# A change to a kernel

A Trainium2 kernel in raw Bass. Each change is traced through the code before it is run; then its result is given, and at the end why.

## The inputs

From the reference program:

~~~python
kernel_name = 'mk_prb_d1_jaxref_r8_3e673c'
~~~

The reference program's inputs, by name, type and shape:

~~~text
L0_attn_x: float32 [8, 512, 128]
L0_attn_ln_g: float32 [128]
L0_attn_ln_b: float32 [128]
L0_attn_combine_w: float32 [128, 256]
L0_attn_combine_b: float32 [128]
L0_attn_f_in_w: float32 [512, 128]
L0_attn_f_conv_w: float32 [256, 4]
L0_attn_f_conv_b: float32 [256]
L0_attn_f_x_w: float32 [40, 256]
L0_attn_f_dt_w: float32 [256, 8]
L0_attn_f_dt_b: float32 [256]
L0_attn_f_A_log: float32 [256, 16]
L0_attn_f_D: float32 [256]
L0_attn_f_out_w: float32 [128, 256]
L0_attn_b_in_w: float32 [512, 128]
L0_attn_b_conv_w: float32 [256, 4]
L0_attn_b_conv_b: float32 [256]
L0_attn_b_x_w: float32 [40, 256]
L0_attn_b_dt_w: float32 [256, 8]
L0_attn_b_dt_b: float32 [256]
L0_attn_b_A_log: float32 [256, 16]
L0_attn_b_D: float32 [256]
L0_attn_b_out_w: float32 [128, 256]
L0_ffn_router_w: float32 [8, 128]
L0_ffn_gate_w: float32 [8, 352, 128]
L0_ffn_up_w: float32 [8, 352, 128]
L0_ffn_down_w: float32 [8, 128, 352]
~~~

## The kernel

This version passes the check below. Parts that the changes do not touch are left out, as marked.

~~~python
import concourse.bass as bass
from concourse import mybir
from contextlib import ExitStack
F32 = mybir.dt.float32
I32 = mybir.dt.int32
U32 = mybir.dt.uint32
ALU = mybir.AluOpType
ACT = mybir.ActivationFunctionType
AX_X = mybir.AxisListType.X
P = 128
NB, L, H = 8, 512, 128
KB = L // P
NBLK = NB * KB
DI, DS, DR, NTAP = 256, 16, 8, 4
NDBC = DR + 2 * DS
G, DD = 4, 32
R = DS // G
J = DI // DD
RH = 2
NSTEP = J * R // RH
UNITS = 2 * NB
E, IF, IFP = 8, 352, 384
NCH = IFP // P
NTILE = NBLK + E - 1
EPS = 1e-5
LAST = UNITS * NSTEP
NP = 3
# ... lines 28 to 41 stand in the diff
    return [b for b in range(1, NB) if NSTEP * 2 * b + k == m]
def ln_step(c, part):
    if c == 0:
        return (0, 0, 0, 1, 2)[part]
    return (0, 1, 3, 4, 5)[part] if c == 1 else 2 + 4 * (c - 2) + (0, 4, 6, 7, 8)[part]
def norms(m, part):
# ... lines 48 to 54 stand in the diff
def gather_step(b):
    return G0 + 4 * b if b >= NB - LATE else max(G0 + 4 * b, NSTEP * (2 * b + 2) + 10)
def gathers(m, k):
    return [b for b in range(NB) if gather_step(b) + k == m]
def late_step(b):
    return NSTEP * (2 * b + 2) + (7 if b < NB - 1 else 1)
# ... lines 61 to 69 stand in the diff
    return m + 1 - sum(x <= m for x in C_ON_DVE)
def c_on_dve(m):
    return sum(x <= m for x in C_ON_DVE)
def mamba_moe_kernel(nc, x, in_wT, conv_wT, x_wT, dt_wT, A_log, out_w, comb_wT, comb_b,
                     col_vectors, router_wT, gate_up, down, consts, out):
    ctx = ExitStack()
    with ctx:
        def sb(name, shape, dt=F32):
            return ctx.enter_context(nc.sbuf_tensor(name, shape, dt))
        def sem(name):
            return ctx.enter_context(nc.semaphore(name))
        def sems(name, n):
            return [sem(f"{name}{i}") for i in range(n)]
# ... lines 83 to 85 left out
        base_d = dram("base_scratch", (NBLK * P, H))
        attn_d = dram("attn_scratch", (NBLK * P, H))
        sorted_d = dram("sorted_tokens", (NTILE * P, H))
        ffn_d = dram("sorted_ffn", (NTILE * P, H))
        dbc_d = dram("dbc_scratch", (2, NDBC, L))
        def by_batch(t, b):
            return t.rearrange("(b k p) h -> b p k h", b=NB, p=P)[b]
        cst = sb("cst", [P, C_END])
        ones = sb("ones", [P, P])
        neg_half = sb("neg_half", [P, 2 * KB])
# ... lines 96 to 102 stand in the diff
        rw = sb("rw", [P, E])
        comb_bias = sb("comb_bias", [1, H])
        xn = sb("xn", [P, KB, H])
        xn2 = sb("xn2", [P, KB, H])
        stats = sb("stats", [P, KB, 6])
        moments = sb("moments", [P, NB, KB, 2])
        rstd = sb("rstd", [P, NB, 2, KB])
        shift = sb("shift", [P, NB, 2, KB])
        xnT = sb("xnT", [P, L])
        xpad = sb("xpad", [P, 2, L + 6])
# ... lines 113 to 119 stand in the diff
        B_rep = sb("B_rep", [P, 2, R, L])
        C_rep = sb("C_rep", [P, 2, R, L])
        dA = sb("dA", [P, NA, R * L + 1])
        hs = sb("hs", [P, NH, RH * L])
# ... lines 124 to 134 stand in the diff
        xin = attn_in
        logits = sb("logits", [P, NBLK, E])
        pos_u = sb("pos_u", [P, NBLK], U32)
        ej_i = sb("ej_i", [P, NTILE], I32)
        small = sb("small", [P, 64])
        def bank(name):
            return ctx.enter_context(nc.psum_tensor(name, [P, 512], F32))
        Y, F, M = bank("y"), bank("front"), bank("moe")
        in_b = ctx.enter_context(nc.psum_tensor("in_b", [P, R + 1, L], F32))
        ident = cst[:, C_ID:C_ID + P]
        tri = cst[:, C_TRI:C_TRI + P]
        sel = cst[:, C_SEL:C_SEL + DD]
        def spread(j):
            return cst[:, C_SPREAD + j % 4 * P:C_SPREAD + (j % 4 + 1) * P]
# ... lines 149 to 156 left out
        def scratch(i, n=NBLK * E):
            return gu_w[:, i // 3, :, :].rearrange("p a b -> p (a b)")[:, (i % 3) * 256:(i % 3) * 256 + n]
        in_front, in_rest = sem("in_front"), sem("in_rest")
        in_x = sems("in_x", 2)
        out_xn = sem("out_xn")
        out_base = sems("out_base", 2)
        in_again = sem("in_again")
        out_dbc = sem("out_dbc")
        in_bc = sems("in_bc", 2)
        in_pair = sems("in_pair", NP)
        in_base, out_attn = sem("in_base"), sem("out_attn")
# ... lines 168 to 194 stand in the diff
            if v == 0:
                e.wait_ge(dve_delta, h + 1)
            else:
                e.wait_ge(pool_delta, 2 * (v - 1) + h + 1)
        def wait_du(e, v, h):
            if v == 0:
# ... lines 201 to 206 stand in the diff
                e.wait_ge(dve_C, c_on_dve(m))
        def wait_pair(e, q):
# ... lines 209 to 212 left out
        def sync_program(e):
# ... lines 214 to 217 left out
            e.dma_start(cols[:, 0:NCOL], col_vectors).then_inc(in_front, 16)
# ... lines 219 to 233 left out
            def load_bc(v):
# ... lines 235 to 238 left out
                if v >= 2:
                    e.wait_ge(dve_mult, NSTEP * (v - 1))
                    wait_c(e, NSTEP * (v - 1) - 1)
                for dst, row in ((B_rep, DR), (C_rep, DR + DS)):
                    e.dma_start(dst[:, k, :, :].rearrange("p r t -> p (r t)"),
                                dbc_d[k, row:row + DS, :].rearrange("(g r) t -> g (r t)", g=G)
                                .unsqueeze(0).broadcast_to([DD, G, R * L])).then_inc(in_bc[k], 16)
            def load_pair(v, p):
# ... lines 247 to 250 left out
                for j in range(2):
                    c = (2 * p + j) % 4 * DD
                    e.dma_start(delta_rep[:, q % NP, j, :], tmpA[c:c + DD, p // 2, :]
                                .unsqueeze(1).broadcast_to([DD, G, L])).then_inc(in_pair[q % NP], 16)
# ... lines 255 to 258 left out
            e.wait_ge(pool_zero, 1)
            flat = sorted_d.rearrange("(n p) h -> p n h", p=P)
# ... lines 261 to 267 stand in the diff
                for c in norms(m, 0):
                    if c >= 1:
# ... lines 270 to 274 left out
                for v in fronts(m, -10):
# ... lines 276 to 290 left out
                if s == NSTEP - 2 and u % 2 == 1:
                    b = u // 2
                    e.wait_ge(out_base[b % 2], 16 * (b // 2 + 1))
                    if b >= 1:
# ... lines 295 to 302 stand in the diff
                    if R0 + 2 + 2 * c == m:
                        e.wait_ge(out_xn, 16 * (c + 1))
# ... lines 305 to 308 left out
                for n in tiles_at(m, 0):
                    w = n % NW
# ... lines 311 to 313 left out
                        e.wait_ge(dve_route, N_TILE_EXPERT)
                    if n >= 2:
# ... lines 316 to 327 stand in the diff
                    if b < NB - LATE:
                        e.wait_ge(pool_fin, b + 1)
                        e.dma_start(by_batch(out, b), fin[b % 2][:, :, :]).then_inc(out_fin[b % 2], 16)
                for b in gathers(m, 0):
                    if b < NB - LATE:
# ... lines 333 to 338 left out
            e.wait_ge(out_attn, 16 * NB)
            for k in range(2):
                e.wait_ge(out_fin[k], 16 * (NB - LATE) // 2)
        def tensor_program(e):
# ... lines 343 to 351 left out
            def router(c):
                e.wait_ge(act_xnT, c + 1)
                for k in range(KB):
                    i = e.matmul(M[:, k * E:(k + 1) * E], xnT[:, k * P:(k + 1) * P], rw[:, :], start=True, stop=True)
                i.then_inc(pe_logits, 1)
            def turn_x(b):
                e.wait_ge(act_xn2, b + 1)
                if b == 0:
                    e.wait_ge(in_front, 64)
# ... lines 361 to 367 stand in the diff
            def in_proj(v, h, part):
                b, d = divmod(v, 2)
                if part:
                    pass
                elif h:
                    e.wait_ge(act_xi, 2 * v + 1)
                elif d == 0:
                    e.wait_ge(act_xpad, b + 1)
                    if v == 0:
# ... lines 377 to 384 stand in the diff
                                 start=(k == 0), stop=(k == NTAP - 1))
                if part:
                    i.then_inc(pe_in, 1)
            def z_proj(v, h):
                b, d = divmod(v, 2)
                if h:
                    e.wait_ge(act_zs, 2 * v + 1)
                else:
                    e.wait_ge(act_xi, 2 * v + 2)
                e.matmul(F[:, :], w_in[:, d, NTAP, h * P:(h + 1) * P], xpad[:, b % 2, 3:3 + L],
                         start=True, stop=True).then_inc(pe_z, 1)
            def x_proj(v):
                d = v % 2
                e.wait_ge(act_zs, 2 * v + 2)
# ... lines 399 to 403 left out
            def dt_proj(v, h):
# ... lines 405 to 409 left out
                e.matmul(F[:, :], w_dt[:, d, h * P:(h + 1) * P], dbc[0:DR, :], start=True, stop=True).then_inc(pe_dt, 1)
            def spread_du(v, j):
# ... lines 412 to 418 stand in the diff
                e.wait_ge(act_dt, 2)
# ... lines 420 to 435 stand in the diff
                        c = (2 * p + w) % 4
                        i = e.matmul(Y[c * DD:(c + 1) * DD, :], sel, hs[:, (m + 2 * w + rh) % NH, r * L:(r + 1) * L],
                                     start=False, stop=(rh == 1 and r == RH - 1), skip_group_check=True)
                if rh:
                    i.then_inc(pe_y, 1)
            def bias_mm(b):
# ... lines 442 to 455 stand in the diff
                i.then_inc(pe_out, 1)
            e.wait_ge(in_rest, 112)
            for d in range(2):
                for h in range(2):
                    i = e.matmul(M[:, (2 * d + h) * H:(2 * d + h + 1) * H], outw_t[:, d, h * P:(h + 1) * P],
# ... lines 461 to 463 left out
            in_proj(0, 0, 0)
            in_proj(0, 0, 1)
            in_proj(0, 1, 0)
            in_proj(0, 1, 1)
            z_proj(0, 0)
            z_proj(0, 1)
            x_proj(0)
            dt_proj(0, 0)
# ... lines 472 to 477 stand in the diff
                    v, k = divmod(m + 1, NSTEP)
# ... lines 479 to 486 stand in the diff
                    sum_states(u2, s2 // 4, 1)
                for c in norms(m, 2):
                    turn_xn(c)
                for c in norms(m, 3):
# ... lines 491 to 505 stand in the diff
                for v in fronts(m, -10):
                    dt_proj(v, 0)
                for v in fronts(m, -9):
                    dt_proj(v, 1)
                for b in range(NB):
                    if out_step(b, 4) == m:
                        bias_mm(b)
                    for q in range(4):
                        if out_step(b, q) == m:
                            out_mm(b, q)
                if m == R0:
                    e.wait_ge(dve_route, N_PREFIX - 1)
                    e.matmul(M[:, 0:256], tri, scratch(0), start=True, stop=True)
                    e.matmul(M[:, 256:512], ones[:, :], scratch(0), start=True, stop=True).then_inc(pe_route, 1)
                if m == F0 + 5:
                    e.wait_ge(dve_route, N_PREFIX + 1)
                    e.wait_ge(in_xs[0], 16)
                    e.transpose(M[:, IFP:IFP + P], xs[:, 0, :], ident).then_inc(pe_xs, 1)
                for n in tiles_at(m, 8):
# ... lines 525 to 532 stand in the diff
                    i.then_inc(pe_gate, 1)
# ... lines 534 to 553 stand in the diff
            e.dma_start(w_dt[:, :, :], dt_wT).then_inc(in_rest, 16)
            e.dma_start(A_sb[:, :, :, :], A_log).then_inc(in_rest, 16)
# ... lines 556 to 559 left out
            def normalize(dst, src, c, i, done):
                for k in range(KB):
                    o = e.activation(dst[:, k, :], src[:, k, :], ACT.Identity, scale=rstd[:, c, i, k:k + 1],
# ... lines 563 to 576 left out
            def turned_xn(c):
                e.wait_ge(pe_xn_turned, c + 1)
                e.copy(xnT[:, :], M[:, :]).then_inc(act_xnT, 1)
            def keep_logits(c):
                e.wait_ge(pe_logits, c + 1)
                e.copy(logits[:, c * KB:(c + 1) * KB, :].rearrange("p k e -> p (k e)"),
                       M[:, 0:KB * E]).then_inc(act_logits, 1)
            def turned_x(b):
# ... lines 585 to 590 left out
                e.activation(xpad[:, b % 2, 3:3 + L], F[:, :], ACT.Identity,
                             scale=cols[:, 12:13], bias=cols[:, 13:14]).then_inc(act_xpad, 1)
# ... lines 593 to 605 stand in the diff
                if v >= 1:
                    e.wait_ge(out_dbc, 16 * v)
                    e.wait_ge(pe_dt, 2 * v)
                e.copy(dbc[:, :], F[0:NDBC, :]).then_inc(act_dbc, 1)
            def dt_out(v, h):
                e.wait_ge(pe_dt, 2 * v + h + 1)
                if v >= 1:
                    wait_pair(e, 4 * (v - 1) + 2 * h)
                    wait_pair(e, 4 * (v - 1) + 2 * h + 1)
                e.activation(tmpA[:, h, :], F[:, :], ACT.Relu, bias=dt_bias(v % 2, h))
                e.activation(tmpB[:, h, :], F[:, :], ACT.Abs, bias=dt_bias(v % 2, h)).then_inc(act_dt, 1)
            def softplus(v):
                e.wait_ge(act_dt, 2 * v + 2)
                e.activation(tmpB[:, :, :], tmpB[:, :, :], ACT.Exp, scale=-1.0).then_inc(act_exp, 1)
# ... lines 620 to 625 stand in the diff
                q, d = 4 * u + p, u % 2
# ... lines 627 to 633 left out
                src = delta_rep[:, q % NP, jj, 1:L] if d == 0 else delta_rep[:, q % NP, jj, 0:L - 1]
                for r in range(RH * rh, RH * rh + RH):
                    i = e.activation(dA[:, m // 2 % NA, r * L + 1:(r + 1) * L], src, ACT.Exp,
                                     scale=A_sb[:, d, 2 * p + jj, r:r + 1])
# ... lines 638 to 646 left out
            z_act(0, 0)
            z_act(0, 1)
            dbc_out(0)
            dt_out(0, 0)
            dt_out(0, 1)
            softplus(0)
            for j in range(2):
                e.wait_ge(pe_first, j + 1)
                e.copy(delta_rep[:, 0, j, :], (F, M)[j][:, :]).then_inc(act_first, 1)
# ... lines 656 to 676 stand in the diff
                        e.copy(xsT[:, (n + 1) % 2, :], M[:, IFP:IFP + P]).then_inc(act_xsT, 1)
                if m + LEAD < LAST:
# ... lines 679 to 681 left out
                for c in norms(m, 3):
# ... lines 683 to 701 stand in the diff
                    turned_x(b)
        def vector_program(e):
            def moments_of(c):
# ... lines 705 to 713 left out
                e.tensor_scalar(rstd[:, c, 0, :], moments[:, c, :, 1], EPS, None, ALU.add).then_inc(dve_norm, 1)
                e.wait_ge(dve_norm, 4 * c + 3)
                e.scalar_tensor_tensor(rstd[:, c, 1, :], rstd[:, c, 0, :], EPS, moments[:, c, :, 1],
                                       ALU.mult, ALU.add).then_inc(dve_norm, 1)
            def shifts(c):
                e.wait_ge(pool_rstd, c + 1)
                e.scalar_tensor_tensor(shift[:, c, :, :], rstd[:, c, :, :], -1.0,
                                       moments[:, c, :, 0].unsqueeze(1).broadcast_to([P, 2, KB]),
                                       ALU.mult, ALU.mult).then_inc(dve_shift, 1)
            def du_B(m):
                u, s = divmod(m, NSTEP)
                e.wait_ge(pe_du, J * u + s // 2 + 1)
# ... lines 726 to 733 left out
                e.tensor_tensor(to, in_b[:, R * (s // 2 % 2), :].unsqueeze(1).broadcast_to([P, R, L]), by,
                                ALU.mult).then_inc(dve_mult, 2)
            def scan(m, first, n):
                d = (m // NSTEP) % 2
                if m >= NH:
                    e.wait_ge(pe_y, (m + 1 - NH) // 4 + 1)
# ... lines 740 to 748 left out
                if d == 0:
                    e.tensor_tensor_scan(to, a[:, first:first + n], b, 0.0, ALU.mult, ALU.add).then_inc(dve_scan, done)
                else:
                    e.tensor_tensor_scan(to[:, ::-1], a[:, first + 1:first + n + 1][:, ::-1], b[:, ::-1], 0.0,
                                         ALU.mult, ALU.add).then_inc(dve_scan, done)
            def times_C(m):
                u, s = divmod(m, NSTEP)
                p, rh, jj = place(s)
                e.wait_ge(dve_scan, m + 1)
# ... lines 758 to 774 stand in the diff
                one, val, pref, cnt, cum, tmp = (scratch(i) for i in range(6))
                ke, ek = "p (k e) -> p k e", "p (e k) -> p e k"
                iota = cst[:, C_IOTA:C_IOTA + E].unsqueeze(1).broadcast_to([P, NBLK, E])
                best, low = small[:, 0:32], small[:, 32:64]
                e.wait_ge(act_logits, NB)
                e.tensor_reduce(best, logits[:, :, :], AX_X, ALU.max).then_inc(dve_route, 1)
                e.wait_ge(dve_route, 1)
                e.tensor_tensor(val.rearrange(ke, e=E), logits[:, :, :],
                                best.unsqueeze(2).broadcast_to([P, NBLK, E]), ALU.is_ge).then_inc(dve_route, 1)
                e.wait_ge(dve_route, 2)
                e.scalar_tensor_tensor(val.rearrange(ke, e=E), val.rearrange(ke, e=E), -float(E), iota,
                                       ALU.mult, ALU.add).then_inc(dve_route, 1)
                e.wait_ge(dve_route, 3)
                e.tensor_reduce(low, val.rearrange(ke, e=E), AX_X, ALU.min).then_inc(dve_route, 1)
                e.wait_ge(dve_route, 4)
                e.tensor_tensor(one.rearrange("p (e k) -> p k e", e=E), val.rearrange(ke, e=E),
                                low.unsqueeze(2).broadcast_to([P, NBLK, E]), ALU.is_equal).then_inc(dve_route, 1)
                e.wait_ge(pe_route, 1)
                e.tensor_copy(cnt, M[:, 256:512]).then_inc(dve_route, 1)
                e.tensor_copy(pref, M[:, 0:256]).then_inc(dve_route, 1)
                e.wait_ge(dve_route, 7)
                e.tensor_tensor_scan(cum, cst[:, C_NOTFIRST:C_NOTFIRST + 256], cnt, 0.0,
                                     ALU.mult, ALU.add).then_inc(dve_route, 1)
                e.wait_ge(dve_route, 8)
                e.tensor_tensor(pref, pref, cum, ALU.add).then_inc(dve_route, 1)
# ... lines 800 to 804 left out
                e.tensor_tensor(tmp.rearrange(ek, e=E), total, thr, ALU.is_gt).then_inc(dve_route, 1)
                e.wait_ge(dve_route, 11)
                ntile, end, first = small[:, 0:E], small[:, E:2 * E], small[:, 2 * E:3 * E]
                e.tensor_reduce(ntile, tmp.rearrange(ek, e=E), AX_X, ALU.add).then_inc(dve_route, 1)
                e.wait_ge(dve_route, 12)
                e.tensor_tensor_scan(end, ones[:, 0:E], ntile, 0.0, ALU.mult, ALU.add).then_inc(dve_route, 1)
# ... lines 811 to 813 left out
                e.scalar_tensor_tensor(
                    pref.rearrange(ek, e=E), first.unsqueeze(2).broadcast_to([P, E, NBLK]), float(P),
                    pref.rearrange(ek, e=E), ALU.mult, ALU.add).then_inc(dve_route, 1)
                e.wait_ge(dve_route, 15)
                e.tensor_tensor(pref, pref, one, ALU.mult).then_inc(dve_route, 1)
                e.wait_ge(dve_route, 16)
                e.tensor_reduce(low, pref.rearrange("p (e k) -> p k e", e=E), AX_X, ALU.add).then_inc(dve_route, 1)
# ... lines 821 to 828 left out
                e.tensor_reduce(tmp[:, 0:NTILE], te.rearrange("p (n e) -> p n e", e=E), AX_X,
                                ALU.add).then_inc(dve_route, 1)
                e.wait_ge(dve_route, 21)
                e.tensor_scalar(ej_i[:, :], tmp[:, 0:NTILE], float(E - 1), None, ALU.min).then_inc(dve_route, 1)
# ... lines 833 to 835 left out
            e.memset(xpad[:, :, L + NTAP - 1:], 0.0).then_inc(dve_const, 1)
            e.memset(dA[:, :, 0:R * L + 1:L], 0.0).then_inc(dve_const, 1)
            moments_of(0)
            e.wait_ge(in_front, 64)
            for d in range(2):
                e.tensor_tensor(w_in[:, d, 0:NTAP, :],
                                inw_t[:, d, 0:DI].unsqueeze(1).broadcast_to([P, NTAP, DI]),
                                cwb[:, d, :, :], ALU.mult).then_inc(dve_win, 1)
# ... lines 844 to 853 stand in the diff
                e.wait_ge(act_log, h + 1)
# ... lines 855 to 861 stand in the diff
                    if c:
# ... lines 863 to 866 left out
                for b in range(NB - LATE, NB):
                    if late_step(b) == m:
                        e.wait_ge(in_gather[b % 2], 64 * (b // 2 + 1))
# ... lines 870 to 894 stand in the diff
                    scan(m - 1, 0, R * L)
                elif m == LAST - 1:
                    for first in (0, RH * L):
                        scan(m - 1, first, RH * L)
# ... lines 899 to 901 left out
        def gpsimd_program(e):
# ... lines 903 to 908 left out
            def add_base(c):
                e.wait_ge(act_xn, c + 1)
                if c == 0:
# ... lines 912 to 918 stand in the diff
                    if c:
# ... lines 920 to 935 stand in the diff
                            if k == 0:
                                e.wait_ge(in_sort[c % 2], 16 * (c // 2 + 1))
                            if c == 0 and k == 0:
                                e.wait_ge(dve_route, N_POS)
                                e.wait_ge(out_clear, 160)
                            e.indirect_dma_start(
                                out=sorted_d, out_offset=bass.IndirectOffsetOnAxis(
                                    ap=pos_u[:, c * KB + k:c * KB + k + 1], axis=0),
                                in_=attn_in[:, c % 2, k, :], in_offset=None).then_inc(out_sort[c % 2], 16)
                for b in gathers(m, 8):
                    if b < NB - LATE:
                        e.wait_ge(in_attn[b % 2], 16 * (b // 2 + 1))
                        e.wait_ge(in_gather[b % 2], 64 * (b // 2 + 1))
                        e.tensor_tensor(fin[b % 2][:, :, :], fin[b % 2][:, :, :], attn_in[:, b % 2, :, :],
                                        ALU.add).then_inc(pool_fin, 1)
                for b in gathers(m, 0):
                    if b == 0:
                        e.wait_ge(out_ys[0], 16 * (NTILE + 1) // 2)
                        e.wait_ge(out_ys[1], 16 * (NTILE // 2))
                    if b == 1:
                        e.wait_ge(out_xn, 16 * NB)
                        e.wait_ge(pool_base, NB)
                        e.wait_ge(pe_xn_turned, NB)
# ... lines 959 to 965 left out
                if m < LAST and m not in C_ON_DVE:
                    p, rh, jj = place(s)
# ... lines 968 to 970 left out
                    e.tensor_tensor(hs[:, m % NH, :], hs[:, m % NH, :],
                                    C_rep[:, u % 2, RH * rh:RH * rh + RH, :].rearrange("p r t -> p (r t)"),
                                    ALU.mult).then_inc(pool_C, 1)
# ... lines 974 to 979 left out
def shape_constants():
# ... lines 981 to 987 left out
    c[:, C_NOTFIRST:C_NOTFIRST + E * NBLK] = np.tile(np.arange(NBLK) > 0, E)
# ... lines 989 to 991 left out
def kernel(**inputs):
# ... lines 993 to 1000 left out
    gate_up = np.zeros((E, P, 2, IFP), np.float32)
    gate_up[:, :, 0, :IF] = a["L0_ffn_gate_w"].transpose(0, 2, 1)
    gate_up[:, :, 1, :IF] = a["L0_ffn_up_w"].transpose(0, 2, 1)
    down = np.zeros((E, IFP, H), np.float32)
# ... lines 1005 to 1034 left out
~~~

## The check

Each version is built for the chip and then run in the instruction-level simulator with its race detector on. The run must end, and the outputs must be finite and agree with the reference within bounds. A version can fail by a data race, a semaphore race, a deadlock, NaN or inf, wrong values, a read of memory that it has not written, or a refusal by the build. The simulator fills memory that was never written with NaN and refuses most reads of bytes that still belong to an earlier tile.

## Change 1, to the kernel above

~~~diff
--- before.py
+++ after.py
@@ -28,14 +28,14 @@
 NA, NH = 3, 8
 LEAD = 4
 LATE = 2
-NW = 3
+NW, ND = 3, 4
 C_ON_DVE = (LAST - 5, LAST - 3, LAST - 1)
 C_ID, C_TRI, C_SEL, C_IOTA, C_THR, C_NOTFIRST, C_TILE = 0, 128, 256, 288, 296, 328, 584
 C_SPREAD = C_TILE + NTILE
 C_END = C_SPREAD + 4 * P
 NCOL = 14
 def front_step(v, k):
-    return NSTEP * v + k
+    return max(NSTEP * v + k, 0)
 def fronts(m, k):
     return [v for v in range(1, UNITS) if front_step(v, k) == m]
 def turns(m, k):
@@ -48,7 +48,7 @@
     return [c for c in range(NB) if ln_step(c, part) == m]
 R0 = ln_step(NB - 1, 4) + 1
 F0 = R0 + 24
-G0 = F0 + 3 * NTILE + 14
+G0 = F0 + 3 * NTILE + 17
 def tiles_at(m, k, more=0):
     n, off = divmod(m - F0 - k, 3)
     return [n] if off == 0 and 0 <= n < NTILE + more else []
@@ -61,9 +61,9 @@
 def out_step(b, k):
     s0 = NSTEP * (2 * b + 1)
     if b < NB - 1:
-        return s0 + NSTEP + (9, 9, 9, 9, 9, 11)[k]
-    return s0 + (14, 14, 15, NSTEP + 4, 14, NSTEP + 4)[k]
-STEPS = max(LAST + 4, late_step(NB - 1) + 1, out_step(NB - 1, 5) + 1, gather_step(NB - 1) + 9)
+        return s0 + NSTEP + (13, 13, 13, 13, 13, 14, 15)[k]
+    return s0 + (15, 15, 16, NSTEP + 4, 15, NSTEP + 4, NSTEP + 4)[k]
+STEPS = max(LAST + 4, late_step(NB - 1) + 1, out_step(NB - 1, 6) + 1, gather_step(NB - 1) + 9)
 def place(s):
     return s // 4, s % 2, (s // 2) % 2
 def c_on_pool(m):
@@ -96,7 +96,7 @@
         w_in = sb("w_in", [P, 2, NTAP + 1, DI])
         w_x = sb("w_x", [P, 2, 2, NDBC])
         w_dt = sb("w_dt", [DR, 2, DI])
-        diag_D = sb("diag_D", [P, 2, 2, P])
+        diag_D = sb("diag_D", [P, P])
         w_out = sb("w_out", [P, 2, 2, H])
         cols = sb("cols", [P, 16])
         A_sb = sb("A_sb", [P, 2, J, R])
@@ -113,7 +113,7 @@
         xi = sb("xi", [P, 2, 2, L])
         tmpA = sb("tmpA", [P, 2, L])
         tmpB = sb("tmpB", [P, 2, L])
-        du = sb("du", [P, 2, 2, L])
+        du = sb("du", [P, 3, L])
         zs = sb("zs", [P, 2, 2, L])
         dbc = sb("dbc", [NDBC, L])
         delta_rep = sb("delta_rep", [P, NP, 2, L])
@@ -124,11 +124,11 @@
         yg = sb("yg", [P, 2, 2, L])
         base_in = sb("base_in", [P, KB, H])
         gu_w = sb("gu_w", [P, NW, 2, IFP])
-        dn_w = sb("dn_w", [P, NW, NCH, H])
+        dn_w = sb("dn_w", [P, ND, NCH, H])
         xs = sb("xs", [P, 2, H])
         xsT = sb("xsT", [P, 2, P])
-        th_f = sb("th_f", [P, 2, IFP])
-        act_f = sb("act_f", [P, 2, IFP])
+        th_f = sb("th_f", [P, 3, IFP])
+        up_f = sb("up_f", [P, 2, IFP])
         ys = sb("ys", [P, 2, H])
         fin = (sb("fin", [P, KB, H]), xn)
         attn_in = sb("attn_in", [P, 2, KB, H])
@@ -168,27 +168,29 @@
         out_clear = sem("out_clear")
         in_sort, out_sort = sems("in_sort", 2), sems("out_sort", 2)
         in_xs = sems("in_xs", 2)
-        in_expert = sems("in_expert", NW)
+        in_expert, in_down = sems("in_expert", NW), sems("in_down", ND)
         out_ys = sems("out_ys", 2)
         in_gather = sems("in_gather", 2)
         in_attn, out_fin = sems("in_attn", 2), sems("out_fin", 2)
         pe_wout, pe_xn_turned, pe_logits, pe_x_turned = sem("pe_wout"), sem("pe_xn_turned"), sem("pe_logits"), sem("pe_x_turned")
         pe_in, pe_z, pe_dbc, pe_dt = sem("pe_in"), sem("pe_z"), sem("pe_dbc"), sem("pe_dt")
-        pe_first, pe_du, pe_D, pe_y, pe_out = sem("pe_first"), sem("pe_du"), sem("pe_D"), sem("pe_y"), sem("pe_out")
+        pe_first, pe_du, pe_y, pe_out = sem("pe_first"), sem("pe_du"), sem("pe_y"), sem("pe_out")
         pe_route, pe_xs, pe_gate, pe_up, pe_down = sem("pe_route"), sem("pe_xs"), sem("pe_gate"), sem("pe_up"), sem("pe_down")
         act_xnT, act_logits, act_xpad = sem("act_xnT"), sem("act_logits"), sem("act_xpad")
         act_xn, act_xn2 = sem("act_xn"), sem("act_xn2")
         act_xi, act_zs, act_dbc, act_dt = sem("act_xi"), sem("act_zs"), sem("act_dbc"), sem("act_dt")
         act_exp, act_log, act_A, act_decay = sem("act_exp"), sem("act_log"), sem("act_A"), sem("act_decay")
         act_first, act_thf, act_xsT, act_ys = sem("act_first"), sem("act_thf"), sem("act_xsT"), sem("act_ys")
+        act_y, act_D, act_up, act_out = sem("act_y"), sem("act_D"), sem("act_up"), sem("act_out")
         dve_const, dve_win, dve_diag, dve_wout = sem("dve_const"), sem("dve_win"), sem("dve_diag"), sem("dve_wout")
         dve_norm, dve_shift = sem("dve_norm"), sem("dve_shift")
         dve_delta, dve_du = sem("dve_delta"), sem("dve_du")
         dve_mult, dve_scan, dve_C, dve_gated = sem("dve_mult"), sem("dve_scan"), sem("dve_C"), sem("dve_gated")
-        dve_sum, dve_route, dve_acted = sem("dve_sum"), sem("dve_route"), sem("dve_acted")
+        dve_sum, dve_route = sem("dve_sum"), sem("dve_route")
         dve_late = sem("dve_late")
         pool_zero, pool_rstd, pool_base, pool_fin = sem("pool_zero"), sem("pool_rstd"), sem("pool_base"), sem("pool_fin")
         pool_delta, pool_du, pool_C = sem("pool_delta"), sem("pool_du"), sem("pool_C")
+        pool_gated, pool_acted, pool_sum = sem("pool_gated"), sem("pool_acted"), sem("pool_sum")
         N_PREFIX = 6
         N_POS, N_TILE_EXPERT = 19, 22
         def wait_delta(e, v, h):
@@ -201,6 +203,18 @@
                 e.wait_ge(dve_du, h + 1)
             else:
                 e.wait_ge(pool_du, 2 * (v - 1) + h + 1)
+        def wait_gated(e, i):
+            if i < 2 * UNITS - 1:
+                e.wait_ge(pool_gated, i + 1)
+            else:
+                e.wait_ge(dve_gated, 1)
+        def wait_sum(e, b):
+            if b < NB - 1:
+                e.wait_ge(pool_sum, b + 1)
+            else:
+                e.wait_ge(dve_sum, 1)
+        def du_slot(v, h):
+            return 1 + v % 2 if h else 0
         def wait_c(e, m):
             e.wait_ge(pool_C, c_on_pool(m))
             if c_on_dve(m):
@@ -261,7 +275,7 @@
             for n in range(0, NTILE, KB):
                 w = min(KB, NTILE - n)
                 e.dma_start(flat[:, n:n + w, :],
-                            act_f[:, :, :].rearrange("p a c -> p (a c)")[:, 0:w * H].rearrange(
+                            up_f[:, :, :].rearrange("p a c -> p (a c)")[:, 0:w * H].rearrange(
                                 "p (n h) -> p n h", h=H)).then_inc(out_clear, 16)
             for m in range(STEPS):
                 u, s = divmod(m, NSTEP)
@@ -295,8 +309,8 @@
                         e.wait_ge(out_attn, 16 * b)
                     e.dma_start(base_in[:, :, :], by_batch(base_d, b)).then_inc(in_base, 16)
                 for b in range(NB):
-                    if out_step(b, 5) == m:
-                        e.wait_ge(dve_sum, b + 1)
+                    if out_step(b, 6) == m:
+                        wait_sum(e, b)
                         dst = out if b >= NB - LATE else attn_d
                         e.dma_start(by_batch(dst, b), base_in[:, :, :]).then_inc(out_attn, 16)
                 for c in range(NB):
@@ -316,12 +330,16 @@
                         e.wait_ge(pe_xs, n - 1)
                     e.dma_start(xs[:, n % 2, :], sorted_d[n * P:(n + 1) * P, :]).then_inc(in_xs[n % 2], 16)
                     if n >= NW:
-                        e.wait_ge(pe_down, n - NW + 1)
-                    for dst, src in ((gu_w[:, w, :, :].rearrange("p a c -> p (a c)"), gate_up),
-                                     (dn_w[:, w, :, :].rearrange("p a c -> p (a c)"), down)):
-                        ex = e.value_load(ej_i[0:1, n:n + 1], min_val=0, max_val=E - 1)
-                        e.dma_start(dst, src[bass.ds(ex, 1)].rearrange("a p c -> p (a c)")).then_inc(in_expert[w], 16)
-                for n in tiles_at(m, 13):
+                        e.wait_ge(pe_up, n - NW + 1)
+                    ex = e.value_load(ej_i[0:1, n:n + 1], min_val=0, max_val=E - 1)
+                    e.dma_start(gu_w[:, w, :, :].rearrange("p a c -> p (a c)"),
+                                gate_up[bass.ds(ex, 1)].rearrange("a p c -> p (a c)")).then_inc(in_expert[w], 16)
+                    if n >= ND:
+                        e.wait_ge(pe_down, n - ND + 1)
+                    ex = e.value_load(ej_i[0:1, n:n + 1], min_val=0, max_val=E - 1)
+                    e.dma_start(dn_w[:, n % ND, :, :].rearrange("p a c -> p (a c)"),
+                                down[bass.ds(ex, 1)].rearrange("a p c -> p (a c)")).then_inc(in_down[n % ND], 16)
+                for n in tiles_at(m, 17):
                     e.wait_ge(act_ys, n + 1)
                     e.dma_start(ffn_d[n * P:(n + 1) * P, :], ys[:, n % 2, :]).then_inc(out_ys[n % 2], 16)
                 for b in gathers(m, 8):
@@ -361,7 +379,7 @@
                 else:
                     e.wait_ge(act_dt, 2 * (2 * b - 1) + 2)
                     if b >= 2:
-                        e.wait_ge(dve_sum, b - 1)
+                        e.wait_ge(act_out, b - 1)
                 for k in range(KB):
                     i = e.transpose(F[:, k * P:(k + 1) * P], xn2[:, k, :], ident)
                 i.then_inc(pe_x_turned, 1)
@@ -377,8 +395,8 @@
                         e.wait_ge(dve_win, 4)
                 else:
                     e.wait_ge(act_dt, 2 * (v - 1) + 2)
-                    if b >= 2:
-                        e.wait_ge(dve_sum, b - 1)
+                    if b >= 1:
+                        e.wait_ge(act_out, b)
                 for k in range(2 * part, 2 * part + 2):
                     at = k if d == 0 else 2 * (NTAP - 1) - k
                     i = e.matmul(F[:, :], w_in[:, d, k, h * P:(h + 1) * P], xpad[:, b % 2, at:at + L],
@@ -412,7 +430,7 @@
                 wait_du(e, v, j // 4)
                 if J * v + j >= 2:
                     e.wait_ge(dve_scan, 2 * (J * v + j - 1))
-                e.matmul(in_b[:, R * (j % 2), :], spread(j), du[:, v % 2, j // 4, :],
+                e.matmul(in_b[:, R * (j % 2), :], spread(j), du[:, du_slot(v, j // 4), :],
                          start=True, stop=True).then_inc(pe_du, 1)
             def first_pair():
                 wait_delta(e, 0, 0)
@@ -420,16 +438,13 @@
                 e.wait_ge(dve_wout, 1)
                 for j in range(2):
                     e.matmul((F, M)[j][:, :], spread(j), tmpA[:, 0, :], start=True, stop=True).then_inc(pe_first, 1)
-            def skip_mm(u, h):
-                i = 2 * u + h
-                if i == 0:
-                    e.wait_ge(dve_diag, 4)
-                else:
-                    e.wait_ge(dve_gated, i)
-                e.matmul(Y[:, :], diag_D[:, u % 2, h, :], xi[:, u % 2, h, :],
-                         start=True, stop=False, skip_group_check=True).then_inc(pe_D, 1)
+            def first_skip():
+                e.wait_ge(dve_diag, 1)
+                e.matmul(Y[:, :], diag_D[:, :], xi[:, 0, 0, :], start=True, stop=False, skip_group_check=True)
             def sum_states(u, p, rh):
                 m = NSTEP * u + 4 * p
+                if m and p % 2 == 0 and rh == 0:
+                    e.wait_ge(act_D, 2 * u + p // 2)
                 wait_c(e, m + 2 + rh)
                 for r in range(RH):
                     for w in range(2):
@@ -442,14 +457,14 @@
                 if b < NB - 1:
                     e.wait_ge(act_dt, 2 * (2 * b + 3) + 2)
                 else:
-                    e.wait_ge(dve_sum, NB - 1)
+                    e.wait_ge(act_out, NB - 1)
                 if b == 0:
                     e.wait_ge(dve_const, 1)
                 e.matmul(F[:, :].rearrange("p (k h) -> p k h", k=KB), ones[0:1, :],
                          comb_bias[:, :].unsqueeze(1).broadcast_to([1, KB, H]),
                          start=True, stop=False, skip_group_check=True)
             def out_mm(b, q):
-                e.wait_ge(dve_gated, 4 * b + q + 1)
+                wait_gated(e, 4 * b + q)
                 for k in range(KB):
                     i = e.matmul(F[:, k * H:(k + 1) * H], yg[:, q // 2, q % 2, k * P:(k + 1) * P],
                                  w_out[:, q // 2, q % 2, :], start=False, stop=(q == 3), skip_group_check=True)
@@ -472,6 +487,7 @@
             dt_proj(0, 1)
             first_pair()
             spread_du(0, 0)
+            first_skip()
             for m in range(STEPS):
                 u, s = divmod(m, NSTEP)
                 if m % 2 and m + 1 < LAST:
@@ -479,8 +495,6 @@
                     spread_du(v, k // 2)
                 if m >= 5 and m - 5 < LAST and (m - 5) % 4 == 0:
                     u2, s2 = divmod(m - 5, NSTEP)
-                    if s2 % 8 == 0:
-                        skip_mm(u2, s2 // 8)
                     sum_states(u2, s2 // 4, 0)
                 if m >= 6 and m - 6 < LAST and (m - 6) % 4 == 0:
                     u2, s2 = divmod(m - 6, NSTEP)
@@ -491,15 +505,17 @@
                     router(c)
                 for b in turns(m, -18):
                     turn_x(b)
+                for v in fronts(m, -17):
+                    in_proj(v, 0, 0)
+                for v in fronts(m, -16):
+                    in_proj(v, 0, 1)
                 for v in fronts(m, -15):
-                    in_proj(v, 0, 0)
+                    in_proj(v, 1, 0)
                 for v in fronts(m, -14):
-                    in_proj(v, 0, 1)
+                    in_proj(v, 1, 1)
                 for v in fronts(m, -13):
-                    in_proj(v, 1, 0)
+                    z_proj(v, 0)
                 for v in fronts(m, -12):
-                    in_proj(v, 1, 1)
-                    z_proj(v, 0)
                     z_proj(v, 1)
                 for v in fronts(m, -11):
                     x_proj(v)
@@ -525,8 +541,10 @@
                     w = n % NW
                     e.wait_ge(act_xsT, n + 1)
                     if n:
-                        e.wait_ge(dve_acted, n)
-                    e.wait_ge(in_expert[w], 32 * (n // NW + 1))
+                        e.wait_ge(act_up, n)
+                    if n >= 3:
+                        e.wait_ge(act_ys, n - 2)
+                    e.wait_ge(in_expert[w], 16 * (n // NW + 1))
                     for c in range(NCH):
                         i = e.matmul(M[:, c * P:(c + 1) * P], gu_w[:, w, 0, c * P:(c + 1) * P], xsT[:, n % 2, :],
                                      start=True, stop=True)
@@ -534,20 +552,25 @@
                     if n + 1 < NTILE:
                         e.wait_ge(in_xs[(n + 1) % 2], 16 * ((n + 1) // 2 + 1))
                         e.transpose(M[:, IFP:IFP + P], xs[:, (n + 1) % 2, :], ident).then_inc(pe_xs, 1)
-                for n in tiles_at(m, 9, 1):
+                for n in tiles_at(m, 9, 2):
                     e.wait_ge(act_thf, min(n + 1, NTILE))
                     e.wait_ge(act_xsT, min(n + 2, NTILE))
-                    if n:
-                        e.wait_ge(dve_acted, n)
+                    if n >= NTILE:
+                        e.wait_ge(act_up, NTILE)
+                    if n > NTILE:
+                        e.wait_ge(act_ys, NTILE - 1)
                     for c in range(NCH if n < NTILE else 0):
                         i = e.matmul(M[:, c * P:(c + 1) * P], gu_w[:, n % NW, 1, c * P:(c + 1) * P], xsT[:, n % 2, :],
                                      start=True, stop=True)
                     if n < NTILE:
                         i.then_inc(pe_up, 1)
-                    for c in range(NCH if n else 0):
-                        i = e.matmul(M[:, IFP:IFP + H], act_f[:, (n - 1) % 2, c * P:(c + 1) * P],
-                                     dn_w[:, (n - 1) % NW, c, :], start=(c == 0), stop=(c == NCH - 1))
-                    if n:
+                    if n >= 2:
+                        e.wait_ge(pool_acted, n - 1)
+                        e.wait_ge(in_down[(n - 2) % ND], 16 * ((n - 2) // ND + 1))
+                    for c in range(NCH if n >= 2 else 0):
+                        i = e.matmul(M[:, IFP:IFP + H], th_f[:, (n - 2) % 3, c * P:(c + 1) * P],
+                                     dn_w[:, (n - 2) % ND, c, :], start=(c == 0), stop=(c == NCH - 1))
+                    if n >= 2:
                         i.then_inc(pe_down, 1)
         def scalar_program(e):
             e.dma_start(w_x[:, :, :, :], x_wT).then_inc(in_rest, 16)
@@ -593,13 +616,13 @@
             def xi_act(v, h):
                 e.wait_ge(pe_in, 2 * v + h + 1)
                 if v >= 2:
-                    e.wait_ge(pe_D, 2 * (v - 2) + 2)
+                    e.wait_ge(act_D, 2 * (v - 2) + 1)
                     wait_du(e, v - 2, 1)
                 e.activation(xi[:, v % 2, h, :], F[:, :], ACT.Silu, bias=conv_bias(v % 2, h)).then_inc(act_xi, 1)
             def z_act(v, h):
                 e.wait_ge(pe_z, 2 * v + h + 1)
                 if v >= 2:
-                    e.wait_ge(dve_gated, 2 * (v - 2) + h + 1)
+                    wait_gated(e, 2 * (v - 2) + h)
                 e.activation(zs[:, v % 2, h, :], F[:, :], ACT.Silu).then_inc(act_zs, 1)
             def dbc_out(v):
                 e.wait_ge(pe_dbc, v + 1)
@@ -620,6 +643,17 @@
                 e.wait_ge(act_exp, v + 1)
                 for h in range(2):
                     e.activation(tmpB[:, h, :], tmpB[:, h, :], ACT.Ln, bias=1.0).then_inc(act_log, 1)
+            def next_y(i):
+                u, h = divmod(i, 2)
+                e.wait_ge(pe_y, 2 * i + 2)
+                if u >= 2:
+                    e.wait_ge(pe_out, 4 * (u // 2))
+                e.copy(yg[:, u % 2, h, :], Y[:, :]).then_inc(act_y, 1)
+                u, h = divmod(i + 1, 2)
+                e.wait_ge(act_y, i + 1)
+                e.wait_ge(act_xi, i + 2)
+                e.activation(Y[:, :], xi[:, u % 2, h, :], ACT.Copy,
+                             scale=cols[:, 8 + 2 * (u % 2) + h:9 + 2 * (u % 2) + h]).then_inc(act_D, 1)
             def decay(m):
                 u, s = divmod(m, NSTEP)
                 p, rh, jj = place(s)
@@ -656,21 +690,53 @@
             for m in range(LEAD):
                 decay(m)
             for m in range(STEPS):
-                for n in tiles_at(m, 10, 1):
-                    if n:
-                        e.wait_ge(pe_down, n)
-                        if n >= 3:
-                            e.wait_ge(out_ys[(n - 1) % 2], 16 * ((n - 1) // 2))
-                        e.copy(ys[:, (n - 1) % 2, :], M[:, IFP:IFP + H]).then_inc(act_ys, 1)
+                for v in fronts(m, -15):
+                    xi_act(v, 0)
+                for v in fronts(m, -13):
+                    xi_act(v, 1)
+                for v in fronts(m, -12):
+                    z_act(v, 0)
+                for v in fronts(m, -11):
+                    z_act(v, 1)
+                for v in fronts(m, -10):
+                    dbc_out(v)
+                for v in fronts(m, -9):
+                    dt_out(v, 0)
+                for v in fronts(m, -8):
+                    dt_out(v, 1)
+                    softplus(v)
+                if m % 8 == 3 and 0 <= m // 8 - 1 < 2 * UNITS - 1:
+                    next_y(m // 8 - 1)
+                for b in range(NB - 1):
+                    if out_step(b, 5) == m:
+                        e.wait_ge(pe_out, 4 * b + 4)
+                        if b == 0:
+                            e.wait_ge(pe_logits, NB)
+                        else:
+                            e.wait_ge(pool_sum, b)
+                        e.copy(xnT[:, :], F[:, :]).then_inc(act_out, 1)
+                for n in tiles_at(m, 10, 2):
+                    if n < NTILE:
+                        e.wait_ge(pe_up, n + 1)
+                        if n == 0:
+                            e.wait_ge(out_clear, 160)
+                        if n >= 2:
+                            e.wait_ge(pool_acted, n - 1)
+                        e.copy(up_f[:, n % 2, :], M[:, 0:IFP]).then_inc(act_up, 1)
+                    if n >= 2:
+                        e.wait_ge(pe_down, n - 1)
+                        if n >= 4:
+                            e.wait_ge(out_ys[n % 2], 16 * ((n - 2) // 2))
+                        e.copy(ys[:, n % 2, :], M[:, IFP:IFP + H]).then_inc(act_ys, 1)
                 if m == F0 + 6:
                     e.wait_ge(pe_xs, 1)
                     e.copy(xsT[:, 0, :], M[:, IFP:IFP + P]).then_inc(act_xsT, 1)
                 for n in tiles_at(m, 9):
                     e.wait_ge(pe_gate, n + 1)
                     e.wait_ge(pe_xs, min(n + 2, NTILE))
-                    if n >= 2:
-                        e.wait_ge(dve_acted, n - 1)
-                    e.activation(th_f[:, n % 2, :], M[:, 0:IFP], ACT.Silu).then_inc(act_thf, 1)
+                    if n >= 3:
+                        e.wait_ge(pe_down, n - 2)
+                    e.activation(th_f[:, n % 3, :], M[:, 0:IFP], ACT.Silu).then_inc(act_thf, 1)
                     if n + 1 < NTILE:
                         if n >= 1:
                             e.wait_ge(pe_up, n)
@@ -683,19 +749,6 @@
                     turned_xn(c)
                 for c in norms(m, 4):
                     keep_logits(c)
-                for v in fronts(m, -13):
-                    xi_act(v, 0)
-                for v in fronts(m, -12):
-                    xi_act(v, 1)
-                    z_act(v, 0)
-                    z_act(v, 1)
-                for v in fronts(m, -10):
-                    dbc_out(v)
-                for v in fronts(m, -9):
-                    dt_out(v, 0)
-                for v in fronts(m, -8):
-                    dt_out(v, 1)
-                    softplus(v)
                 for b in turns(m, -19):
                     norm_two(b)
                 for b in turns(m, -17):
@@ -758,17 +811,14 @@
                 e.tensor_tensor(hs[:, m % NH, :], hs[:, m % NH, :],
                                 C_rep[:, u % 2, RH * rh:RH * rh + RH, :].rearrange("p r t -> p (r t)"),
                                 ALU.mult).then_inc(dve_C, 1)
-            def gate(u, h):
-                e.wait_ge(pe_y, 4 * u + 2 * h + 2)
-                if u >= 2:
-                    e.wait_ge(pe_out, 4 * (u // 2))
+            def last_gate():
+                u, h = UNITS - 1, 1
+                e.wait_ge(pe_y, 4 * UNITS)
+                e.wait_ge(pe_out, 4 * (u // 2))
                 e.tensor_tensor(yg[:, u % 2, h, :], Y[:, :], zs[:, u % 2, h, :], ALU.mult).then_inc(dve_gated, 1)
-            def out_add(b):
-                e.wait_ge(pe_out, 4 * b + 4)
-                if b >= NB - LATE:
-                    e.wait_ge(dve_late, b - (NB - LATE) + 1)
-                else:
-                    e.wait_ge(in_base, 16 * (b + 1))
+            def last_out():
+                e.wait_ge(pe_out, 4 * NB)
+                e.wait_ge(dve_late, LATE)
                 e.tensor_tensor(base_in[:, :, :].rearrange("p k h -> p (k h)"), F[:, :],
                                 base_in[:, :, :].rearrange("p k h -> p (k h)"), ALU.add).then_inc(dve_sum, 1)
             def route():
@@ -844,10 +894,7 @@
                 e.tensor_copy(w_in[:, d, NTAP, :], inw_t[:, d, DI:2 * DI]).then_inc(dve_win, 1)
                 if d == 0:
                     shifts(0)
-            for d in range(2):
-                for h in range(2):
-                    e.tensor_scalar(diag_D[:, d, h, :], ident, cols[:, 8 + 2 * d + h:9 + 2 * d + h], None,
-                                    ALU.mult).then_inc(dve_diag, 1)
+            e.tensor_scalar(diag_D[:, :], ident, cols[:, 8:9], None, ALU.mult).then_inc(dve_diag, 1)
             e.wait_ge(pe_wout, 1)
             e.tensor_copy(w_out[:, :, :, :].rearrange("p d h o -> p (d h o)"), M[:, :]).then_inc(dve_wout, 1)
             for h in range(2):
@@ -855,7 +902,7 @@
                 e.tensor_tensor(tmpA[:, h, :], tmpA[:, h, :], tmpB[:, h, :], ALU.add).then_inc(dve_delta, 1)
                 e.wait_ge(dve_delta, h + 1)
                 e.wait_ge(act_xi, h + 1)
-                e.tensor_tensor(du[:, 0, h, :], tmpA[:, h, :], xi[:, 0, h, :], ALU.mult).then_inc(dve_du, 1)
+                e.tensor_tensor(du[:, du_slot(0, h), :], tmpA[:, h, :], xi[:, 0, h, :], ALU.mult).then_inc(dve_du, 1)
             for m in range(STEPS):
                 u, s = divmod(m, NSTEP)
                 for c in norms(m, 1):
@@ -870,25 +917,12 @@
                         e.wait_ge(in_base, 16 * (b + 1))
                         e.tensor_tensor(base_in[:, :, :], base_in[:, :, :], fin[b % 2][:, :, :],
                                         ALU.add).then_inc(dve_late, 1)
-                for b in range(NB):
-                    if out_step(b, 5) == m:
-                        out_add(b)
+                if out_step(NB - 1, 6) == m:
+                    last_out()
                 if m == R0:
                     route()
-                for n in tiles_at(m, 11):
-                    e.wait_ge(act_thf, n + 1)
-                    e.wait_ge(pe_up, n + 1)
-                    if n == 0:
-                        e.wait_ge(out_clear, 160)
-                    else:
-                        e.wait_ge(act_ys, n)
-                    if n >= 2:
-                        e.wait_ge(pe_down, n - 1)
-                    e.tensor_tensor(act_f[:, n % 2, :], th_f[:, n % 2, :], M[:, 0:IFP], ALU.mult).then_inc(dve_acted, 1)
-                if s == 11 and u < UNITS:
-                    gate(u, 0)
-                if s == 3 and 1 <= u <= UNITS:
-                    gate(u - 1, 1)
+                if m == LAST + 3:
+                    last_gate()
                 if m < LAST and m % 2 == 0:
                     du_B(m)
                 elif m < LAST - 1:
@@ -912,7 +946,7 @@
                     e.wait_ge(act_xn2, 1)
                 e.tensor_tensor(xin[:, c % 2, :, :], xin[:, c % 2, :, :], xn[:, :, :], ALU.add).then_inc(pool_base, 1)
             inverse_root(0)
-            e.memset(act_f[:, :, :], 0.0).then_inc(pool_zero, 1)
+            e.memset(up_f[:, :, :], 0.0).then_inc(pool_zero, 1)
             for m in range(STEPS):
                 u, s = divmod(m, NSTEP)
                 for c in norms(m, 1):
@@ -920,16 +954,36 @@
                         inverse_root(c)
                 for c in norms(m, 2):
                     add_base(c)
-                for v in fronts(m, -7):
-                    for h in range(2):
+                for h in range(2):
+                    for v in fronts(m, -7 + h):
                         e.wait_ge(act_log, 2 * v + h + 1)
                         e.tensor_tensor(tmpA[:, h, :], tmpA[:, h, :], tmpB[:, h, :], ALU.add).then_inc(pool_delta, 1)
                         e.wait_ge(pool_delta, 2 * (v - 1) + h + 1)
                         e.wait_ge(act_xi, 2 * v + h + 1)
-                        if v >= 2:
-                            e.wait_ge(pe_du, J * (v - 1))
-                        e.tensor_tensor(du[:, v % 2, h, :], tmpA[:, h, :], xi[:, v % 2, h, :],
+                        if v >= 1 + h:
+                            e.wait_ge(pe_du, J * (v - 1 - h) + 4 + 4 * h)
+                        e.tensor_tensor(du[:, du_slot(v, h), :], tmpA[:, h, :], xi[:, v % 2, h, :],
                                         ALU.mult).then_inc(pool_du, 1)
+                if m % 8 == 4 and 0 <= m // 8 - 1 < 2 * UNITS - 1:
+                    i = m // 8 - 1
+                    k = (slice(None), i // 2 % 2, i % 2, slice(None))
+                    e.wait_ge(act_y, i + 1)
+                    e.wait_ge(act_zs, i + 1)
+                    e.tensor_tensor(yg[k], yg[k], zs[k], ALU.mult).then_inc(pool_gated, 1)
+                for n in tiles_at(m, 11):
+                    e.wait_ge(act_up, n + 1)
+                    e.wait_ge(act_thf, n + 1)
+                    e.tensor_tensor(th_f[:, n % 3, :], th_f[:, n % 3, :], up_f[:, n % 2, :],
+                                    ALU.mult).then_inc(pool_acted, 1)
+                for b in range(NB - 1):
+                    if out_step(b, 6) == m:
+                        e.wait_ge(act_out, b + 1)
+                        if b >= NB - LATE:
+                            e.wait_ge(dve_late, b - (NB - LATE) + 1)
+                        else:
+                            e.wait_ge(in_base, 16 * (b + 1))
+                        t = base_in[:, :, :].rearrange("p k h -> p (k h)")
+                        e.tensor_tensor(t, t, xnT[:, :], ALU.add).then_inc(pool_sum, 1)
                 for c in range(NB):
                     for k in range(KB):
                         if R0 + 3 + 2 * c + k // 2 == m:
~~~

### Trace

1. Hunks, in order.
- Constants: `ND = 4`, `front_step` clamped at 0, `G0` +3, `out_step` gains a seventh entry.
- Buffers: `diag_D` [P,P], `du` 3 slots, `dn_w` 4 slots, `th_f` 3 slots, `act_f` renamed `up_f`.
- Semaphores: new `in_down`, `act_y/D/up/out`, `pool_gated/acted/sum`; `pe_D` and `dve_acted` removed.
- Helpers `wait_gated`, `wait_sum`, `du_slot`.
- Sync: split expert loads; `ys` store at k=17.
- Tensor: F waits on `act_out`; `first_skip`; `sum_states` waits on `act_D`; fronts earlier; down lags two tiles.
- Scalar: `next_y` (Y to `yg`, then seeds Y), F to `xnT`, `up_f` copy.
- Vector: only `last_gate` and `last_out` remain.
- Pool: `du`, gating, `th_f*up_f`, `base_in + xnT`.

2. Constants. NSTEP=16, UNITS=16, LAST=256, NTILE=39, R0=2+20+8+1=31, F0=55, G0=189. SBUF net growth per partition: -1536-2048+1536+1536 = -512 bytes. The moved pool operands are all SBUF. Space and legality hold.

3. Clamp. v=1, k=-17 gives step 0 and k=-16 gives step 0. The loop order gives part 0, then part 1. `in_proj(1,0,0)` waits `act_dt` 2, a prologue value. `first_pair` writes F earlier and `act_first` copies it out. `spread_du(0,0)` sits between them; whether a wait covers that copy lies partly in left-out lines. This is taken up in step 10.

4. Seeding Y. ACT writes Y and the `start=False` matmuls follow. The Trainium skill, "PSUM — Partial Sum Buffer", states that engine writes leave the bits alone and that a matmul adds where the bit is set. `first_skip` writes all of Y with `start=True`, and no later `start=True` touches Y. Every bit stays set, so the seed accumulates. `sum_states(u,p,0)` waits `act_D` 2u+p//2 = i, produced by `next_y(i-1)` at step 8i+3, and PE reaches it at 8i+5. `pe_y` 2i+2 comes from step 8i+10. `act_xi` i+2 is raised earlier on the same queue: i=1 needs 3, from `xi_act(1,0)` at step 1. The Y chain is ordered. `last_gate` needs `pe_y` 64, which follows seed 31.

5. `xi` reuse. `xi_act(v,h)` waits `act_D` 2v-3, the seed of group (v-2,1), at step 16v-21. That also covers (v-2,0). For v=2, `act_D` 1 implies `pe_y` 2, hence `first_skip`. No reader is left open.

6. `yg`. `next_y` at u=2, h=0 runs at step 43 and waits `pe_out` 4, issued at step 32+13=45. Is that a cycle? ACT blocks at its step 43 until PE completes step 45. PE between 43 and 45 executes `sum_states` at m=45 (`(45-5)%4==0`, u2=2, s2=8, p=2, rh=0). That call waits `act_D` 2·2+1 = 5. `act_D` 5 comes from `next_y(4)`: m//8-1=4 gives m=43, and i=4 is u=2, h=0.

7. Order inside PE step 45. The block `if m >= 5 and m - 5 < LAST and (m - 5) % 4 == 0` precedes `for b in range(NB): if out_step(b, 4) == m: bias_mm(b)` in the loop body. `out_step(0,q)` = 16+16+13 = 45 for q=0..4. So PE stalls at `e.wait_ge(act_D, 5)` before it issues any `out_mm(0,q)`. `pe_out` is raised only at the end of `out_mm` (`i.then_inc(pe_out, 1)`), so it is 0 at that point. ACT in `next_y(4)` stands at `e.wait_ge(pe_out, 4 * (u // 2))` = 4, ahead of the copy and the activation that would raise `act_D` to 5. Counting `act_D`: `next_y(0..3)` at steps 11, 19, 27, 35 give 4, and nothing else increments it. Each engine waits on the other. In the passing code, `out_mm(0)` stood at step 41, before `gate(2,0)` at 43, which is why no cycle arose there. The cycle is certain on every schedule.

8. What remains is whether a fault comes before step 45. `du` slot 0: pool writes (v,0) at 16v-7 after `pe_du` 8(v-1)+4, the four spreads of v-1 with j<4. For h=1, v=2, it waits `pe_du` 8, all of v=0, whose slot 1 it reuses. Spread j=3 of v-1 is issued at 16(v-1)+5, before the write. `spread_du` waits `wait_du` before reading. Both directions are covered.

9. `zs` and gating. The pool gate i waits `act_y` and `act_zs` i+1. `z_act(2,h)` at steps 20 and 21 waits `pool_gated` 1 and 2, raised at pool steps 12 and 20. Gate 1 needs `next_y(1)` at step 19, which comes earlier. `next_y(i)` for u<2 is the first write of `yg` under that name; any aliasing would be in left-out lines.

10. Bank F before step 45.
- v=1: `in_proj(1,0,0)` at step 0 overwrites F after `first_pair`. `act_first` 1 marks the copy out of F. The printed waits are `act_dt` 2, and `wait_du(0,0)` in `spread_du`, neither implying `act_first`. `first_skip` waits `dve_diag` only.
- In the passing code the same write stood at step 1, after `spread_du(0,1)`. With J·v+j=1, that call has no `dve_scan` wait, so it carried no extra ordering either.
- The covering wait, if any, is in left-out lines 377-378, or in the norm turns at step 0 (lines 343-351). M is written in `first_pair` too, and `turn_xn(0)` (`ln_step(0,2)`=0) precedes `in_proj` at step 0 in both versions. Its waits are not printed, so no finding rests here.
- `in_proj(3,0,0)` at step 31 has b=1, d=1 and waits `act_out` 1. `act_out` is first raised at `out_step(0,5)` = 46 on ACT, after `pe_out` 4, which PE issues at step 45.

11. That last item corrects step 7 as to timing. `front_step(3,-17)` = 31. The `else` branch applies for part 0, h=0, d=1: `if b >= 1: e.wait_ge(act_out, b)`, so `act_out` ≥ 1. The only increment before the end is `e.copy(xnT[:, :], F[:, :]).then_inc(act_out, 1)`, behind `e.wait_ge(pe_out, 4 * b + 4)`. PE is stopped at step 31 and never reaches `out_mm(0,·)` at 45. The wait depends on PE's own later instructions. This hang comes first, and the one in step 7 would follow it.

12. The other F waits. `turn_x(b)` waits `act_out` b-1 for b≥2: b=2 at step 64-18=46 needs the value raised at ACT step 46, which is consistent. `bias_mm(0)` waits `act_dt` 8, from `dt_out(3,1)` at step 40, itself behind the stalled `in_proj(3)`.

13. Expert tiles start at step 55, beyond the stall. Briefly: `th_f` slot n%3 is rewritten after `pe_down` n-2, the down of tile n-3. `dn_w` is reloaded after `pe_down` n-3, the down of tile n-4. `up_f` is rewritten after `pool_acted` n-1. The counts agree.

14. Weighing. Two cycles are certain on every schedule. The first is PE at step 31 waiting `act_out` 1, which needs `pe_out` 4 from PE's step 45. The second is `act_D` 5 against `pe_out` 4 at steps 43 and 45. A race on F at step 0 is possible only through unprinted lines and ranks below them. The run should stop in a deadlock.

Verdict before the run: it deadlocks (chance of passing: 2 in 100).

### Result

The version deadlocked.

~~~text
DeadlockException: Deadlock detected!
simulate(): machine quiescent with 45 timeline(s) still parked — deadlock:
  core 0 I-188: parked on SemWait { wait: SyncWait { sync_type: semaphore, id: 119, ant_name: Some("out_sort0"), wait_mode: sem_ge_imm, wait_value: Some(64), wait_reg: None }, receive_overhead_ns: 0 }
  core 0 I-2225: parked on SemWait { wait: SyncWait { sync_type: semaphore, id: 175, ant_name: Some("act_out"), wait_mode: sem_ge_imm, wait_value: Some(1), wait_reg: None }, receive_overhead_ns: 29 }
  core 0 I-4727: parked on SemWait { wait: SyncWait { sync_type: semaphore, id: 185, ant_name: Some("dve_scan"), wait_mode: sem_ge_imm, wait_value: Some(32), wait_reg: None }, receive_overhead_ns: 8 }
[cut]
~~~

## Trying a fix

Step 11 found it: I-2225, act_out at least 1, is in_proj(3,0,0)'s wait. At NSTEP(2b+1)-17 only b-1 outputs are finished, so it needs act_out b-1. Step 7's second cycle needs bias_mm and out_mm before PE's sum_states at step 45, after act_dt 8 at 40: offset 10.

~~~diff
--- before.py
+++ after.py
@@ -62,5 +62,5 @@
     s0 = NSTEP * (2 * b + 1)
     if b < NB - 1:
-        return s0 + NSTEP + (13, 13, 13, 13, 13, 14, 15)[k]
+        return s0 + NSTEP + (10, 10, 10, 10, 10, 14, 15)[k]
     return s0 + (15, 15, 16, NSTEP + 4, 15, NSTEP + 4, NSTEP + 4)[k]
 STEPS = max(LAST + 4, late_step(NB - 1) + 1, out_step(NB - 1, 6) + 1, gather_step(NB - 1) + 9)
@@ -396,6 +396,6 @@
                 else:
                     e.wait_ge(act_dt, 2 * (v - 1) + 2)
-                    if b >= 1:
-                        e.wait_ge(act_out, b)
+                    if b >= 2:
+                        e.wait_ge(act_out, b - 1)
                 for k in range(2 * part, 2 * part + 2):
                     at = k if d == 0 else 2 * (NTAP - 1) - k
~~~

PE then issues out_mm(0,q) at step 42, after pool_gated 4 at step 36 and act_dt 8 at step 40, so pe_out 4 arrives before next_y(4) needs it. The F copy stays at step 46, where turn_x(2) waits for act_out 1. No buffer grows. What remains is a fault that the early hang hid: a race on bank M near the last tiles, or a wait in unprinted lines. A pass is likelier than not. Chance of passing: 77 in 100.

The patched version failed with a data race.

~~~text
PsumBankConflict: PSUM bank conflict (core 0): Activation READ(moe) and the earlier PE WRITE(moe) both use PSUM bank 2, partitions 0-31, and nothing orders them: the earlier instruction is PE instruction #382 and engine Activation is only synchronized with PE instructions through #379. Two engines may not access one 2048-byte PSUM bank within the same 32-partition quadrant at the same time, reads included and whether or not their bytes overlap (here partitions 0-127 on PE and 0-127 on Activation): the bank is one single-ported RAM per partition and the hardware does not arbitrate. On trn2 the NEFF runs to completion and NRT reports TRAINIUM_NC_ERROR_TYPE_PSUM_COLLISION (NRT_EXEC_COMPLETED_WITH_ERR, code 1004), a colliding read can return corrupted data and a colliding Activation or DVE write is mostly dropped; measured for every pairing of a PE write, an Activation read or write and a DVE read or write in one block, clean across quadrants and across banks. Order the two with a semaphore wait, or put them on different banks. (neuron-cc's scheduler fences such pairs, in a pass concours
~~~

### A second try, on top of the first

The first try cured both cycles: no deadlock remains, and a fault they hid shows. The new message has PE #382 and Activation on bank M, with order only through #379. That fits iteration n of tiles_at(m, 9, 2): after the three up matmuls, whose last raises pe_up, three down matmuls of tile n-2 write M. The change placed them there, and ACT's up_f copy waits for pe_up n+1 alone, so it likely reads M beside #380 to #382. Waiting for pe_down n-1 before the copy orders it; PE waits only for pool_acted n-1, raised by an earlier tile, so no cycle forms. The same slip stands at n = NTILE: no gate block waits for act_ys 37, so down 37 may meet ys copy 36. There act_ys n-2 is now waited for.

~~~diff
--- before.py
+++ after.py
@@ -558,6 +558,6 @@
                     if n >= NTILE:
                         e.wait_ge(act_up, NTILE)
-                    if n > NTILE:
-                        e.wait_ge(act_ys, NTILE - 1)
+                    if n >= NTILE:
+                        e.wait_ge(act_ys, n - 2)
                     for c in range(NCH if n < NTILE else 0):
                         i = e.matmul(M[:, c * P:(c + 1) * P], gu_w[:, n % NW, 1, c * P:(c + 1) * P], xsT[:, n % 2, :],
@@ -723,4 +723,5 @@
                         if n >= 2:
                             e.wait_ge(pool_acted, n - 1)
+                            e.wait_ge(pe_down, n - 1)
                         e.copy(up_f[:, n % 2, :], M[:, 0:IFP]).then_inc(act_up, 1)
                     if n >= 2:
~~~

ACT already waited for pe_down n-1 in the same block, just after the copy, so the earlier wait adds no new dependence between steps. At n = 39 and 40, PE waits for act_ys 37 and 38, raised at ACT steps 179 and 182, before PE steps 181 and 184. All other accesses to M in the `tiles_at` blocks alternate through act_thf, act_xsT, act_up and act_ys. What remains is a fault in later steps that neither run reached. Chance of passing: 84 in 100.

The patched version passed the check.

The pass shows both hunks together; neither was run alone, nor was the version run on a chip. The `pe_down` wait cures the bank fault, giving up only the overlap of the `up_f` copy with the down matmuls; moving that copy below the `ys` copy would also do.

In the tries, "The change placed them there" holds only of the tile number: down matmuls, then of tile n-1, already followed the up ones, and what opened the race was moving the reader. "ACT's up_f copy waits for pe_up n+1 alone" omits `pool_acted` n-1, which does not order the copy after the down matmuls of tile n-2. "PE waits only for pool_acted n-1" omits `in_down`. Down 37 could not meet copy 36: `z_proj(12, 1)` at step 180 waits for `act_zs` 25, so that hunk is surplus.

## Why change 1 failed

The rule comes from the code: a wait cannot be met by an increment that depends on later instructions of the waiting engine. The original waited one batch further back (`dve_sum`, b-1, from b=2): first at step 65, on an add at step 43.

The second rule, in the Trainium skill, "PSUM — Partial Sum Buffer", is that two engines may not access one bank and quadrant at once, reads included, even on disjoint columns. A semaphore raised by the up matmuls says nothing of the down matmuls queued behind them. Before the change the reader was VectorE's product, which from n=1 waited for `act_ys` n, and ScalarE raised that only after its wait for `pe_down` n. Moving the read to ScalarE, ahead of its own `pe_down` wait, dropped that order.

With the failing version's cycle a chip would hang too; the Trainium skill, "Debugging Trainium Hangs", lists unsatisfiable semaphore waits as a cause.

The trace in hindsight. Steps 10 and 11 decided the first failure. Step 7's cycle recounts correctly, and step 11 rightly placed it second; no run showed that cycle by itself.

Step 10 is false in "left-out lines 377-378": the diff prints them as `e.wait_ge(dve_win, 4)` and `else:`, with no wait on `act_first`. Steps 3, 9 and 10 rested on left-out lines. The doubt about F at step 0 is settled for the simulator: the patched version keeps the clamp and passes.

Step 13 checked when the tile buffers are rewritten, but not which matmuls share bank M with the `up_f` copy. The race of the first try lay there.

To carry over. When a change raises the count of a wait or shifts steps in a hand-scheduled Bass loop, compute the step of the first such wait and the step of the increment that meets it. Follow that increment's own waits back and check that none needs an instruction placed later on the waiting engine. When a change moves a PSUM read to another engine, check that its waits cover every TensorE write to that bank and quadrant that may still be running, not just the write that made the data.
